# A change to a kernel

A Trainium2 kernel in Tile for eight cores. Each change is traced through the code before it is run; then its result is given, and at the end why.

## The inputs

From the reference program:

~~~python
kernel_name = 'mk_flamingo_gated_d1_seqx_r4_930535'
~~~

The reference program's inputs, by name, type and shape, before any split over the cores:

~~~text
x: bfloat16 [16, 128, 1024]
ctx_4096: bfloat16 [16, 128, 1024]
g_xattn: bfloat16 [1]
g_ffn: bfloat16 [1]
L0_xattn_Wq: bfloat16 [512, 128]
L0_xattn_Wk: bfloat16 [512, 128]
L0_xattn_Wv: bfloat16 [512, 128]
L0_xattn_Wo: bfloat16 [128, 512]
L0_xattn_bo: bfloat16 [128]
L0_xattn_g: bfloat16 [1, 128, 1]
L0_ffn_w_gate: bfloat16 [2752, 1024]
L0_ffn_w_up: bfloat16 [2752, 1024]
L0_ffn_w_down: bfloat16 [1024, 2752]
~~~

## The kernel

This version passes the check below. Parts that the changes do not touch are left out, as marked.

~~~python
import numpy as np
from concourse import mybir
from concourse.masks import make_identity
def input_shard_spec():
    ax = ("core_a", "core_b", "hbm")
    return {
        "x": (ax, None, None),
        "ctx_4096": (ax, None, None),
        "L0_ffn_w_gate": (None, ax),
        "L0_ffn_w_up": (None, ax),
        "L0_ffn_w_down": (ax, None),
    }
F32 = mybir.dt.float32
BF = mybir.dt.bfloat16
ACT = mybir.ActivationFunctionType
ALU = mybir.AluOpType
AX = mybir.AxisListType
EPS = 1e-5
NI = 2752
NJ = 43
# ... lines 21 to 30 left out
        self.by = {}
# ... lines 32 to 34 left out
    def add(self, name, eng, cost, deps, fn, alloc=(), uses=(), boost=0.0):
        opts = eng if isinstance(eng, dict) else {eng: cost}
        d = dict(name=name, opts=opts, deps=list(deps), fn=fn, alloc=list(alloc), uses=list(uses) + [k for k, _ in alloc], boost=boost, prio=0.0)
        assert name not in self.by, name
        self.tasks.append(d)
        self.by[name] = d
# ... lines 41 to 70 left out
        slots = {tag: [0.0] * n for tag, n in self.caps.items()}
# ... lines 72 to 126 left out
def kernel(tc, ins, outs):
# ... lines 128 to 134 left out
    with ExitStack() as es:
        es.enter_context(tc.manual_schedule(engines={ET.PE, ET.Activation, ET.DVE, ET.Pool, ET.SP}))
        P = es.enter_context(tc.sbuf_pool(name="const", bufs=1))
        PS = es.enter_context(tc.psum_pool(name="ps", bufs=1))
        A_cm = tc.sbuf_pool(name="att", bufs=1)
        A = A_cm.__enter__()
        def ps_mm(name="mm"):
            return PS.tile([128, 512], F32, name=name, tag="mm", bufs=2)
        def ps_big(name="big"):
            return PS.tile([128, 1024], F32, name=name, tag="big", bufs=2)
        def ps_tr(name="tr"):
            return PS.tile([128, 1024], BF, name=name, tag="tr", bufs=2)
        nc.scalar.preload_act_table_set("natural_log_exp_and_others")
        ident = P.tile([128, 128], BF, name="ident")
        make_identity(nc, ident[:])
        raw0 = P.tile([128, 11264], BF, name="raw0", tag="u0")
        raw1 = P.tile([128, 11264], BF, name="raw1", tag="u1")
        gu_n = raw0[:, 0:NJ * 128].rearrange("p (j h) -> p j h", h=128)
        wd_n = raw0[:, NJ * 128:NJ * 128 + NI]
        wk_n = raw1[:, 0:512].rearrange("p (t c) -> p t c", c=128)
        wq_n = raw1[:, 512:1024].rearrange("p (t c) -> p t c", c=128)
        wo_n = raw1[:, 1024:1536]
        wv_n = raw1[0:64, 1536:2560].rearrange("p (t c) -> p t c", c=128)
        woT = raw1[0:64, 2560:3584].rearrange("p (t c) -> p t c", c=128)
        junk = raw1[:, 3584:3584 + 2816]
        junk2 = raw1[:, 6400:6400 + NI]
        xs = P.tile([128, 2, 1024], BF, name="xs")
        cs = P.tile([128, 2, 1024], BF, name="cs")
        bo_r = P.tile([1, 128], BF, name="bo_r")
        g_b = P.tile([128, 1], BF, name="g_b")
        gg_b = P.tile([1, 2], BF, name="gg_b")
# ... lines 166 to 173 left out
        nc.sync.dma_start(out=wd_n, in_=wd_d[:, :])
# ... lines 175 to 178 left out
        nc.gpsimd.dma_start(out=bo_r[:], in_=ins["L0_xattn_bo"].rearrange("(o p) -> o p", o=1))
        nc.gpsimd.dma_start(out=g_b[:], in_=ins["L0_xattn_g"].rearrange("a p o -> (a p) o"))
        nc.gpsimd.dma_start(out=gg_b[:, 0:1], in_=ins["g_xattn"].rearrange("(p o) -> p o", o=1))
        nc.gpsimd.dma_start(out=gg_b[:, 1:2], in_=ins["g_ffn"].rearrange("(p o) -> p o", o=1))
        ones = P.tile([128, 128], BF, name="ones")
        nc.vector.memset(ones[:], 1.0)
        ones_f = P.tile([128, 128], F32, name="ones_f")
        nc.vector.memset(ones_f[:], 1.0)
        eps_c = P.tile([128, 1], F32, name="eps_c")
# ... lines 188 to 195 stand in the diff
        nc.vector.memset(halves[:], 0.0)
        nc.vector.memset(halves[0:64, 0:1], 1.0)
        nc.vector.memset(halves[64:128, 1:2], 1.0)
        nc.vector.memset(halves[:, 3:4], 1.0)
        guG = [P.tile([128, 8, gu_cols(a, b)], BF, name=f"guG{i}", tag=f"guG{i}") for i, (a, b) in enumerate(GU_CHUNKS)]
        mine_s = P.tile([1, 4], F32, name="mine_s")
        every_s = P.tile([1, 8, 4], F32, name="every_s")
        guT = P.tile([128, 22, 2, 128], BF, name="guT", tag="guT")
        dT = P.tile([128, 22, 128], BF, name="dT")
        nc.gpsimd.memset(dT[64:128, 21, :], 0.0)
        guf2 = guT[:].rearrange("p t g m -> p (t g m)")
        df = dT[:].rearrange("p t m -> p (t m)")
# ... lines 208 to 210 left out
        wqT = P.tile([128, 512], BF, name="wqT")
        wkT = P.tile([128, 512], BF, name="wkT")
        U = P.tile([128, 8, 128], BF, name="U")
        x2T = P.tile([128, 2, 8, 128], BF, name="x2T")
        acc = P.tile([128, 4], F32, name="acc")
        acc3 = P.tile([128, 4], F32, name="acc3")
        nc.vector.memset(acc3[:], 0.0)
        scl = P.tile([128, 4], F32, name="scl")
        rcp = P.tile([128, 4], F32, name="rcp")
        sums = P.tile([128, 4], F32, name="sums")
        coef = P.tile([128, 1], F32, name="coef")
        tg = P.tile([128, 2], F32, name="tg")
        cf = P.tile([128, 3], F32, name="cf")
        cff = cf[:, 2:3]
        guf = raw0[:, 0:NJ * 128]
# ... lines 226 to 232 stand in the diff
        def ev(n=1024):
            return {"ACT": 0.025 + 0.00086 * n, "DVE": 0.06 + 0.00053 * n}
        def cp(e, dst, srcap):
            if e == "ACT":
                nc.scalar.copy(dst, srcap)
            else:
                nc.vector.tensor_copy(dst, srcap)
        def small_w(nm, src, dst):
            def pe(e):
                T["t" + nm] = pt = ps_tr()
                for t in range(4):
                    nc.tensor.transpose(pt[:, t * 128:(t + 1) * 128], src[:, t, :], ident[:])
            K.add(nm + "tr", "PE", 512, [nm], pe, alloc=[("t" + nm, "tr")])
            K.add(nm + "T", ev(512), 0, [nm + "tr"], lambda e: cp(e, dst[:], T["t" + nm][:, 0:512]), uses=["t" + nm])
        small_w("wk", wk_n, wkT)
        small_w("wq", wq_n, wqT)
        def wo_pe(e):
            T["two"] = pt = ps_tr()
            for h in range(8):
                nc.tensor.transpose(pt[0:64, h * 128:(h + 1) * 128], wo_n[:, h * 64:(h + 1) * 64], ident[:])
        K.add("wotr", "PE", 1024, ["small"], wo_pe, alloc=[("two", "tr")])
        K.add("woT", ev(1024), 0, ["wotr"], lambda e: cp(e, woT.rearrange("p h c -> p (h c)"), T["two"][0:64, :]), uses=["two"])
        def u_pe(hh):
            def f(e):
                T["pu%d" % hh] = pu = ps_mm("pu")
                for h in range(4):
                    nc.tensor.matmul(pu[:, h * 128:(h + 1) * 128], lhsT=wv_n[:, hh * 4 + h, :], rhs=woT[:, hh * 4 + h, :], start=True, stop=True)
            return f
        for hh in range(2):
# ... lines 262 to 280 stand in the diff
                n = 128 if j < 21 else 64
# ... lines 282 to 290 stand in the diff
        K.add("ps", "PE", 200, ["sadd"], f_ps, alloc=[("ps", "mm")])
        K.add("mine", "DVE", 0.07, ["ps"], lambda e: nc.vector.tensor_copy(mine_s[:], T["ps"][0:1, 0:4]), uses=["ps"])
        def f_bs(e):
            inc = cc.remote_dma_broadcast_einops(every_s[:], mine_s[:], remote_sem=S[0], repeat="R p f -> S p R f")
            cc.wait_inc(S[0], inc, acquire=[every_s[:]])
        K.add("bs", "Pool", 0.05, ["mine"], f_bs)
        K.add("bsl", "LNK", 3.0, ["bs"], lambda e: None)
        def f_ps2(e):
            T["ps2"] = p = ps_mm("p_s2")
            nc.tensor.matmul(p[:, 0:32], lhsT=ones_f[0:1, :], rhs=every_s[:].rearrange("p r f -> p (r f)"), start=True, stop=True)
        K.add("ps2", "PE", 250, ["bsl"], f_ps2, alloc=[("ps2", "mm")])
        def f_rcp(e):
            nc.vector.tensor_reduce(out=sums[:], in_=T["ps2"][:, 0:32].rearrange("p (r f) -> p f r", f=4), axis=AX.X, op=ALU.add)
            nc.vector.tensor_scalar(scl[:], sums[:], 1.0 / (NI * 1024), None, ALU.mult)
            nc.vector.tensor_scalar(rcp[:], scl[:], EPS, None, ALU.add)
            nc.vector.reciprocal(rcp[:], rcp[:])
        K.add("rcp", "DVE", 0.8, ["ps2"], f_rcp, uses=["ps2"])
        def f_g1(e):
            T["pg"] = p = ps_mm("p_g")
            nc.tensor.matmul(p[:, 0:2], lhsT=ones[0:1, :], rhs=gg_b[:], start=True, stop=True)
        K.add("g1", "PE", 150, ["gg"], f_g1, alloc=[("pgt", "mm")])
        K.add("g2", "ACT", 0.06, ["g1"], lambda e: nc.scalar.activation(tg[:], T["pg"][:, 0:2], ACT.Exp, scale=2.0), uses=["pgt"])
        def f_g3(e):
            nc.vector.tensor_scalar(tg[:], tg[:], 1.0, None, ALU.add)
            nc.vector.reciprocal(tg[:], tg[:])
            nc.vector.tensor_scalar(tg[:], tg[:], -2.0, 1.0, ALU.mult, ALU.add)
            nc.vector.scalar_tensor_tensor(coef[:], tg[:, 0:1], float(np.sqrt(128.0)), g_b[:], ALU.mult, ALU.mult)
        K.add("g3", "DVE", 0.8, ["g2"], f_g3)
        def f_cf(e):
            nc.vector.tensor_tensor(cf[:, 0:1], scl[:, 0:1], scl[:, 1:2], ALU.mult)
            nc.vector.tensor_tensor(cf[:, 1:2], cf[:, 0:1], scl[:, 2:3], ALU.mult)
            nc.vector.tensor_tensor(cf[:, 2:3], cf[:, 1:2], tg[:, 1:2], ALU.mult)
        K.add("cf", "DVE", 0.5, ["rcp", "g3"], f_cf)
        def quant(v, g, e="DVE"):
            vi = v.bitcast(I16)
            eng = nc.gpsimd if e == "Pool" else nc.vector
            eng.tensor_scalar(vi, v, rcp[:, g:g + 1], -1.0, ALU.mult, ALU.max)
            eng.tensor_scalar(v, vi, 1.0, None, ALU.min)
        for i, (a, b) in enumerate(GU_CHUNKS):
            bb = min(b, 21)
            for g in range(2):
                nm = "w%d%d" % (i, g)
                def pe(e, nm=nm, a=a, bb=bb, g=g):
                    T[nm] = pt = ps_tr()
                    for j in range(bb - a):
                        nc.tensor.transpose(pt[:, j * 128:(j + 1) * 128], gu_n[:, g * 21 + a + j, :], ident[:])
                def evf(e, nm=nm, a=a, bb=bb, g=g):
# ... lines 338 to 344 stand in the diff
                    T["wr"] = pt = ps_tr()
                    nc.tensor.transpose(pt[:, 0:128], gu_n[:, 42, :], ident[:])
                K.add("wrtr", "PE", 128, ["rem"], per, alloc=[("wr", "tr")])
                K.add("wrev", ev(128), 0, ["wrtr"], lambda e: cp(e, guT[:, 21, 0, :], T["wr"][:, 0:128]), uses=["wr"])
                def qr(e):
                    for g in range(2):
                        quant(guT[:, 21, 0, g * 64:(g + 1) * 64], g)
                K.add("wrq", "DVE", 0.6, ["wrev", "rcp"], qr)
                qd.append("wrq")
# ... lines 354 to 359 left out
            K.add("snd%d" % i, "Pool", 0.05, qd + (["snd%d" % (i - 1)] if i else ["bs"]), snd)
            K.add("lnk%d" % i, "LNK", 10.0, ["snd%d" % i], lambda e: None)
        DTR = [(0, 6), (6, 11), (11, 17), (17, 22)]
        for k, (a, b) in enumerate(DTR):
            def pe(e, k=k, a=a, b=b):
                T["d%d" % k] = pt = ps_tr()
                for t in range(a, min(b, 21)):
                    nc.tensor.transpose(pt[:, (t - a) * 128:(t - a + 1) * 128], wdv[:, t, :], ident[:])
                if b == 22:
                    nc.tensor.transpose(pt[0:64, 512:640], wd_n[:, 2688:2752], ident[:])
            def evf(e, k=k, a=a, b=b):
                bb = min(b, 21)
                cp(e, dT[:, a:bb, :].rearrange("p t m -> p (t m)"), T["d%d" % k][:, 0:(bb - a) * 128])
                if b == 22:
# ... lines 374 to 380 stand in the diff
        dG = [None, None]
        ccs = {}
        def d_snd(e):
            for i, (a, b) in enumerate(D_CHUNKS):
                dG[i] = P.tile([128, 8, (b - a) * 128], BF, name=f"dG{i}", tag=f"u{i}")
            cm = tc.collective(replica_groups=GROUPS, shared_outs=[g[:] for g in dG], sems=2)
            c2 = cm.__enter__()
            for i, (a, b) in enumerate(D_CHUNKS):
                inc = c2.remote_dma_broadcast_einops(dG[i][:], df[:, a * 128:b * 128], remote_sem=c2.sems[i], repeat="R p f -> S p R f")
                c2.wait_inc(c2.sems[i], inc, acquire=[dG[i][:]])
            cm.__exit__(None, None, None)
        K.add("dsnd", "Pool", 0.1, ["snd3", "lnk2", "sd", "U0", "U1"] + ["d%dq" % k for k in range(4)] + ["w%d%dev" % (i, g) for i in range(4) for g in range(2)], d_snd)
        K.add("dl0", "LNK", 9.5, ["dsnd", "lnk3"], lambda e: None)
        K.add("dl1", "LNK", 9.5, ["dl0"], lambda e: None)
        def att(b):
            cb = cs[:, b, :]
            xb = xs[:, b, :]
            p = "b%d" % b
            R = {}
            def N(s):
                return p + s
            dctx, dx = ("ctx0", "x0") if b == 0 else ("ctx1", "x1d")
            def f(e):
                R["tc"] = pt = ps_tr()
# ... lines 405 to 410 stand in the diff
            K.add(N("ce"), ev(), 0, [N("ct")], f, uses=[N("tc"), N("ctxT")])
            for t in range(4):
                def k1(e, t=t):
                    R["pk", t] = pk = ps_big("pk")
                    for i in range(2):
                        n0 = (2 * t + i) * 128
                        nc.tensor.matmul(pk[:, i * 512:(i + 1) * 512], lhsT=cb[:, n0:n0 + 128], rhs=wkT[:], start=True, stop=True)
                def ke(e, t=t):
                    if t == 0:
                        R["kT"] = A.tile([128, 8, 512], BF, name="kT")
                    nc.scalar.activation(R["kT"][:, 2 * t:2 * t + 2, :].rearrange("p i o -> p (i o)"), R["pk", t][:], ACT.Exp)
                def k3(e, t=t):
                    if t == 0:
                        R["pT"] = ps_mm("pT")
                    for i in (2 * t, 2 * t + 1):
                        nc.tensor.matmul(R["pT"][:], lhsT=R["ctxT"][:, i, :], rhs=R["kT"][:, i, :], start=i == 0, stop=i == 7)
                s = str(t)
                K.add(N("k1" + s), "PE", 1024, ["wkT", dctx] + ([N("k1%d" % (t - 1))] if t else []), k1, alloc=[(N("pk" + s), "big")])
                K.add(N("ke" + s), "ACT", 0.91, [N("k1" + s)] + ([N("ke%d" % (t - 1))] if t else []), ke, uses=[N("pk" + s)] + ([N("kT_")] if t else []), alloc=[] if t else [(N("kT_"), "kT")])
                K.add(N("k3" + s), "PE", 1024, [N("ke" + s), N("ce")] + ([N("k3%d" % (t - 1))] if t else []), k3,
                      uses=[N("kT_"), N("ctxT")] + ([N("pT")] if t else []), alloc=[] if t else [(N("pT"), "mm")])
            def f(e):
                R["pks"] = ps_mm("pks")
                for t in range(4):
                    for i in range(8):
# ... lines 436 to 442 stand in the diff
                nc.vector.tensor_scalar(R["kr"][:], R["kr"][:], 0.125, None, ALU.mult)
            K.add(N("kr"), "DVE", 0.45, [N("ks")], f, uses=[N("pks")])
            def f(e):
                R["TT"] = A.tile([128, 512], BF, name="TT")
                cp(e, R["TT"][:], R["pT"][:])
            K.add(N("TT"), {"ACT": 0.48, "DVE": 0.6}, 0, [N("k33")], f, uses=[N("pT")], alloc=[(N("TTt"), "TT")])
            def f_M(pM):
                for h in range(8):
                    o = (h % 2) * 64
                    nc.tensor.matmul(pM[o:o + 64, (h // 2) * 128:(h // 2 + 1) * 128], lhsT=R["TT"][:, h * 64:(h + 1) * 64], rhs=U[:, h, :], start=True, stop=True)
            def f_MT(pM):
                nc.vector.tensor_tensor(R["MT"][:], pM[:, 0:512].rearrange("p (t c) -> p t c", t=4), R["kr"][:].unsqueeze(2).to_broadcast([128, 4, 128]), ALU.mult)
            def f(e):
                R["pM"] = ps_mm("pM")
                f_M(R["pM"])
            K.add(N("M"), "PE", 700, [N("TT"), "U0", "U1"], f, uses=[N("TTt")], alloc=[(N("pM"), "mm")])
            def f(e):
                R["MT"] = A.tile([128, 4, 128], BF, name="MT")
                f_MT(R["pM"])
            K.add(N("MT"), "DVE", 0.6, [N("M"), N("kr")], f, uses=[N("pM")], alloc=[(N("MTt"), "MT")])
            def bn(nm):
                def f(e, hf):
                    if hf == 0:
                        R["st" + nm] = A.tile([128, 2, 6], F32, name="st_" + nm, tag="st", bufs=2)
                    nc.vector.bn_stats(R["st" + nm][:, hf, :], xb[:, hf * 512:(hf + 1) * 512])
                return f
            def agg(nm):
                def f(e):
                    R["mv" + nm] = A.tile([128, 2], F32, name="mv_" + nm, tag="mv", bufs=2)
                    nc.vector.bn_aggr(R["mv" + nm][:], R["st" + nm][:].rearrange("p a b -> p (a b)"))
                return f
            def rst(nm):
                def f(e):
                    R["rs" + nm] = rs = A.tile([128, 1], F32, name="rs_" + nm, tag="rs", bufs=2)
                    nc.scalar.activation(rs[:], R["mv" + nm][:, 1:2], ACT.Ln, bias=eps_c[:])
                    nc.scalar.activation(rs[:], rs[:], ACT.Exp, scale=-0.5)
                return f
            bna = bn("a")
            K.add(N("bna"), "DVE", 1.2, [dx], lambda e: (bna(e, 0), bna(e, 1)))
            K.add(N("aga"), "DVE", 0.1, [N("bna")], agg("a"))
            K.add(N("rsa"), "ACT", 0.4, [N("aga")], rst("a"))
            def f(e):
                R["xn"] = A.tile([128, 1024], BF, name="xn")
                nc.vector.tensor_scalar(R["xn"][:], xb, R["mva"][:, 0:1], R["rsa"][:], ALU.subtract, ALU.mult)
            K.add(N("xn"), "DVE", 0.46, [N("rsa")], f, alloc=[(N("xnt"), "xn")])
            for g in range(4):
                def q1(e, g=g):
                    R["pq", g] = pq = ps_big("pq")
                    for i in range(2):
# ... lines 492 to 501 stand in the diff
                def en(e, g=g):
                    eng = nc.gpsimd if e == "Pool" else nc.vector
                    eng.tensor_tensor(R["e", g][:], R["e", g][:], R["s", g][:].unsqueeze(2).to_broadcast([128, 16, 64]), ALU.mult)
                def et(e, g=g):
                    if g % 2 == 0:
                        R["eT", g // 2] = A.tile([128, 4, 4, 128], BF, name="eT", bufs=2)
                    R["te", g] = pt = ps_tr()
                    ptv = pt[:].rearrange("p (t i m) -> p t i m", t=4, i=2)
                    env = R["e", g][:].rearrange("p (i h) d -> p i (h d)", i=2)
                    for i in range(2):
                        for t in range(4):
                            nc.tensor.transpose(ptv[:, t, i, :], env[:, i, t * 128:(t + 1) * 128], ident[:])
                def ee(e, g=g):
                    hf = g // 2
                    k = (g % 2) * 2
                    cp(e, R["eT", hf][:, :, k:k + 2, :], R["te", g][:].rearrange("p (t i m) -> p t i m", t=4, i=2))
                s = str(g)
# ... lines 519 to 525 stand in the diff
            def f(e):
                R["bad"] = P.tile([128, 2], F32, name="bad", bufs=2)
                R["bj"] = P.tile([128, 68], F32, name="bj", bufs=2)
                nc.vector.tensor_scalar(R["bj"][:], R["sm"][:], HI, 0.0, ALU.is_gt, ALU.add, accum_out=R["bad"][:, 0:1])
                nc.vector.tensor_scalar(R["bj"][:], R["sm"][:], LO, 0.0, ALU.is_lt, ALU.add, accum_out=R["bad"][:, 1:2])
            K.add(N("gd1"), "DVE", 0.4, [N("qs%d" % g) for g in range(4)] + [N("kr")], f)
            def f(e):
                R["pb"] = ps_mm("pb")
                nc.tensor.matmul(R["pb"][0:1, 0:2], lhsT=ones_f[:, 0:1], rhs=R["bad"][:], start=True, stop=True)
            K.add(N("gd2"), "PE", 200, [N("gd1")], f, alloc=[(N("pb"), "mm")])
            def f(e):
                R["fl"] = P.tile([1, 1], mybir.dt.int32, name="fl", bufs=2)
# ... lines 538 to 555 stand in the diff
                    for i in range(8):
                        nc.tensor.matmul(pT[:, t * 128:(t + 1) * 128], lhsT=R["ctxT"][:, i, :], rhs=kt[:, i, :], start=i == 0, stop=i == 7)
                nc.vector.tensor_copy(R["TT"][:], pT)
                nc.vector.reciprocal(R["kr"][:], sc[:, 4:8])
                nc.vector.tensor_scalar(R["kr"][:], R["kr"][:], 0.125, None, ALU.mult)
                f_M(X1)
                f_MT(X1)
                dq = ke[:].bitcast(F32).rearrange("p (h d) -> p h d", d=64)
# ... lines 564 to 571 stand in the diff
                    nc.vector.tensor_reduce(out=sc[:, 16:24], in_=ev3, axis=AX.X, op=ALU.add)
                    nc.vector.reciprocal(sc[:, 16:24], sc[:, 16:24])
                    nc.vector.tensor_tensor(ev3, ev3, sc[:, 16:24].unsqueeze(2).to_broadcast([128, 8, 64]), ALU.mult)
# ... lines 575 to 596 stand in the diff
                def o2(e, hf=hf):
# ... lines 598 to 631 stand in the diff
            t["boost"] += 300.0
        att(1)
        outv = out.rearrange("(r b) c n -> c r b n", b=2)
        def ffn(b):
            p = "f%d" % b
            R = {}
            for t in range(22):
                m = 128 if t < 21 else 64
                ci = next(i for i, (a, bb) in enumerate(GU_CHUNKS) if a <= t < bb)
                a = GU_CHUNKS[ci][0]
                pr, k = t // 2, t % 2
                def gu(e, t=t, m=m, ci=ci, a=a, pr=pr, k=k):
                    if k == 0:
                        R["pg", pr] = ps_mm("pg").rearrange("p (t g m) -> p t g m", t=2, g=2)
                    if t == 0 and b == 1:
                        inter[1] = P.tile([128, 22, 128], BF, name="inter1", tag="guT")
                    pg = R["pg", pr]
                    for g in range(2):
                        c0 = (t - a) * 256 + g * m
                        for hc in range(8):
                            nc.tensor.matmul(pg[0:m, k, g, :], lhsT=guG[ci][:, hc, c0:c0 + m], rhs=x2T[:, b, hc, :], start=hc == 0, stop=hc == 7)
                key = p + "pg%d" % pr
                K.add(p + "gu%d" % t, "PE", 2048, ["b%dxe" % b, "lnk%d" % ci] + ([p + "gu%d" % (t - 1)] if t else []), gu,
                      uses=[key] if k else [], alloc=[] if k else [(key, "mm")])
                if k == 0:
                    continue
                def gs(e, pr=pr):
                    R["gs", pr] = P.tile([128, 2, 128], F32, name="gs", bufs=2)
                    if pr < 10:
                        nc.scalar.copy(R["gs", pr][:], R["pg", pr][:, :, 0, :])
                    else:
                        for kk, mm in enumerate((128, 64)):
                            nc.scalar.copy(R["gs", pr][0:mm, kk, :], R["pg", pr][0:mm, kk, 0, :])
                def mul(e, pr=pr):
                    dst = inter[b]
                    if pr < 10:
                        nc.vector.tensor_tensor(dst[:, 2 * pr:2 * pr + 2, :], R["gs", pr][:], R["pg", pr][:, :, 1, :], ALU.mult)
                    else:
                        for kk, mm in enumerate((128, 64)):
                            nc.vector.tensor_tensor(dst[0:mm, 2 * pr + kk, :], R["gs", pr][0:mm, kk, :], R["pg", pr][0:mm, kk, 1, :], ALU.mult)
                K.add(p + "gs%d" % pr, "ACT", 0.27, [p + "gu%d" % t], gs, uses=[key], alloc=[(p + "gst%d" % pr, "gs")])
                K.add(p + "mu%d" % pr, "DVE", 0.34, [p + "gs%d" % pr], mul, uses=[key, p + "gst%d" % pr])
            def enter(e):
                if b == 0:
                    A_cm.__exit__(None, None, None)
                    T["L"] = es.enter_context(tc.sbuf_pool(name="late", bufs=1, reuse_waits="tile"))
                    R["yG"] = T["L"].tile([128, 2, 8, 512], BF, name="yG0")
                else:
                    R["yG"] = P.tile([128, 2, 8, 512], BF, name="yG1", tag="guG0")
# ... lines 681 to 683 left out
            for hf in range(2):
# ... lines 685 to 695 left out
                            nc.tensor.matmul(R["py", hf][:], lhsT=inter[b][0:m, t, :],
                                             rhs=dG[ci][0:m, hf * 4:hf * 4 + 4, (t - a) * 128:(t - a + 1) * 128],
                                             start=t == 0, stop=t == 21)
# ... lines 699 to 701 left out
                def yy(e, hf=hf, sl=sl):
                    R["ysb", hf] = T["L"].tile([128, 512], BF, name="ysb", bufs=2)
                    nc.vector.scalar_tensor_tensor(R["ysb", hf][:], R["py", hf][:], cff, xs[:, b, sl], ALU.mult, ALU.add)
                def sn(e, hf=hf, sl=sl):
                    yG, c3 = R["yG"], R["cc"]
                    inc = c3.remote_dma_broadcast_einops(yG[:, hf, :, :], R["ysb", hf][:], remote_sem=c3.sems[hf], repeat="R p f -> S p R f")
# ... lines 708 to 717 left out
~~~

## The check

Each version is built for the chip and then run in the instruction-level simulator with its race detector on. The run must end, and the outputs must be finite and agree with the reference within bounds. A version can fail by a data race, a semaphore race, a deadlock, NaN or inf, wrong values, a read of memory that it has not written, or a refusal by the build. The simulator fills memory that was never written with NaN and refuses most reads of bytes that still belong to an earlier tile. Tile gives a tile its slot at its first write; tiles of one tag take their slots in the order in which the code first writes them, while other ready work may be reordered; a deadlock over slots is found when the kernel is built. The race detector takes semaphore waits and drains, with what follows from them, as order. Queue order serves between TensorE's matmuls and transposes, except in the row-tile case below; on another engine it does not order a compute instruction's write after an earlier compute instruction's read, whatever the distance. It also counts as data races, when nothing orders them, two engines on one PSUM bank and 32-partition quadrant, reads included; two matmuls from different row tiles of one tiling mode into one bank and quadrant; and two Pool instructions in which different Q7 cores both read or both write the same 16 partitions, the cores being counted from each operand's start partition. A wait on an engine's compute instruction covers its earlier compute instructions. Most reads of SBUF or PSUM bytes last written under another tensor's name are refused, padding included.

## Change 1, to the kernel above

~~~diff
--- before.py
+++ after.py
@@ -188,8 +188,6 @@
         nc.vector.memset(eps_c[:], EPS)
         ln_c = P.tile([128, 1], F32, name="ln_c")
         nc.vector.memset(ln_c[:], float(10.0 * np.log(2.0)))
-        ones_r = P.tile([1, 512], BF, name="ones_r")
-        nc.vector.memset(ones_r[:], 1.0)
         tiny_c = P.tile([128, 1], F32, name="tiny_c")
         nc.vector.memset(tiny_c[:], 1e-26)
         halves = P.tile([128, 4], BF, name="halves")
@@ -226,7 +224,7 @@
         wdv = wd_n[:, 0:2688].rearrange("h (q j) -> h j q", j=21)
         inter = [None, None]
         inter[0] = P.tile([128, 22, 128], BF, name="inter0")
-        K = Sched({"mm": 2, "big": 2, "tr": 2, "ctxT": 1, "ke": 1, "kT": 1, "xn": 1, "mxT": 2, "e": 2, "eT": 2, "sq": 1, "rn": 1, "z": 1, "TT": 1, "MT": 1, "gs": 2, "ysb": 2})
+        K = Sched({"mm": 2, "big": 2, "tr": 2, "ctxT": 1, "ke": 1, "kT": 1, "xn": 1, "mxT": 2, "e": 3, "eT": 2, "sq": 1, "rn": 1, "z": 2, "TT": 1, "MT": 1, "gs": 2, "ysb": 2})
         for n, t in (("wk", 3.0), ("ctx0", 3.5), ("x0", 4.2), ("wq", 3.8), ("gate", 7.1), ("up", 9.9), ("rem", 9.9), ("down", 12.6), ("ctx1", 13.5), ("x1d", 14.3), ("small", 7.0), ("gg", 14.0)):
             K.data(n, t)
         T = {}
@@ -262,19 +260,25 @@
             K.add("U%dpe" % hh, "PE", 512, ["woT"], u_pe(hh), alloc=[("pu%d" % hh, "mm")])
             K.add("U%d" % hh, {"ACT": 0.48, "DVE": 0.6}, 0, ["U%dpe" % hh],
                   lambda e, hh=hh: cp(e, U[:, hh * 4:hh * 4 + 4, :].rearrange("p h c -> p (h c)"), T["pu%d" % hh][:]), uses=["pu%d" % hh])
-        K.add("sg", "ACT", 2.45, ["gate"], lambda e: nc.scalar.activation(junk[:, 0:21 * 128], guf[:, 0:21 * 128], ACT.Abs, accum_out=acc3[:, 0:1]))
         U16 = mybir.dt.uint16
-        absu = raw1[:, 3584:3584 + 2816]
-        absd = raw1[:, 6400:6400 + NI]
+        absg = raw1[:, 3584:3584 + 2688]
+        absu = raw1[:, 6272:6272 + 2816]
+        absd = raw1[:, 3584:3584 + NI]
         def bits(dst, src):
             nc.vector.tensor_scalar(dst.bitcast(U16), src.bitcast(U16), 0x7FFF, None, ALU.bitwise_and)
-        K.add("au", "DVE", 1.0, ["up", "rem"], lambda e: bits(absu, guf[:, 21 * 128:43 * 128]))
-        K.add("ad", "DVE", 0.95, ["down"], lambda e: bits(absd, wd_n))
+        K.add("ag", "DVE", 0.82, ["gate"], lambda e: bits(absg, guf[:, 0:21 * 128]))
+        K.add("au", "DVE", 0.85, ["up", "rem"], lambda e: bits(absu, guf[:, 21 * 128:43 * 128]))
+        K.add("ad", "DVE", 0.85, ["down", "sg"], lambda e: bits(absd, wd_n))
+        def f_sg(e):
+            T["sum"] = p = ps_mm("p_sum")
+            for j in range(21):
+                nc.tensor.matmul(p[:, 4:5], lhsT=absg[:, j * 128:(j + 1) * 128], rhs=ones[:, 0:1], start=j == 0, stop=j == 20)
+        K.add("sg", "PE", 600, ["ag"], f_sg, alloc=[("sumt", "mm")])
         def f_su(e):
-            T["sum"] = p = ps_mm("p_sum")
+            p = T["sum"]
             for j in range(22):
                 nc.tensor.matmul(p[:, 0:2], lhsT=absu[:, j * 128:(j + 1) * 128], rhs=(halves[:, 2:4] if j < 21 else halves[:, 0:2]), start=j == 0, stop=j == 21)
-        K.add("su", "PE", 600, ["au"], f_su, alloc=[("sumt", "mm")])
+        K.add("su", "PE", 600, ["au", "sg"], f_su, uses=["sumt"])
         def f_sd(e):
             p = T["sum"]
             for k, j in enumerate([0, 21] + list(range(1, 21))):
@@ -282,9 +286,9 @@
                 nc.tensor.matmul(p[0:n, 2:3], lhsT=absd[:, j * 128:j * 128 + n], rhs=ones[:, 0:1], start=k == 0, stop=k == 21)
         K.add("sd", "PE", 600, ["ad", "su"], f_sd, uses=["sumt"])
         def f_sadd(e):
-            nc.vector.tensor_tensor(acc3[:, 0:1], acc3[:, 0:1], T["sum"][:, 0:1], ALU.add)
-            nc.vector.tensor_copy(acc3[:, 1:3], T["sum"][:, 1:3])
-        K.add("sadd", "DVE", 0.2, ["sg", "sd"], f_sadd, uses=["sumt"])
+            nc.vector.tensor_copy(acc3[:, 0:3], T["sum"][:, 0:3])
+            nc.vector.tensor_tensor(acc3[:, 0:1], acc3[:, 0:1], T["sum"][:, 4:5], ALU.add)
+        K.add("sadd", "DVE", 0.2, ["sd"], f_sadd, uses=["sumt"])
         def f_ps(e):
             T["ps"] = p = ps_mm("p_s")
             nc.tensor.matmul(p[0:1, 0:4], lhsT=ones_f[:, 0:1], rhs=acc3[:], start=True, stop=True)
@@ -338,7 +342,7 @@
                     cp(e, guT[:, a:bb, g, :], T[nm][:, 0:(bb - a) * 128].rearrange("p (j m) -> p j m", m=128))
                 K.add(nm + "tr", "PE", (bb - a) * 128, ["up" if g else "gate"], pe, alloc=[(nm, "tr")])
                 K.add(nm + "ev", ev((bb - a) * 128), 0, [nm + "tr"], evf, uses=[nm])
-                K.add(nm + "q", {"DVE": 0.25 + 0.00055 * (bb - a) * 128, "Pool": 0.3 + 0.0024 * (bb - a) * 128} if i >= 2 else {"DVE": 0.25 + 0.00055 * (bb - a) * 128}, 0, [nm + "ev", "rcp"], lambda e, a=a, bb=bb, g=g: quant(guT[:, a:bb, g, :], g, e))
+                K.add(nm + "q", {"DVE": 0.25 + 0.00055 * (bb - a) * 128}, 0, [nm + "ev", "rcp"], lambda e, a=a, bb=bb, g=g: quant(guT[:, a:bb, g, :], g, e))
             qd = ["w%d0q" % i, "w%d1q" % i]
             if b == 22:
                 def per(e):
@@ -374,7 +378,7 @@
                     cp(e, dT[0:64, 21, :], T["d%d" % k][0:64, 512:640])
             K.add("d%dtr" % k, "PE", (b - a) * 128, ["down"], pe, alloc=[("d%d" % k, "tr")])
             K.add("d%dev" % k, ev((b - a) * 128), 0, ["d%dtr" % k], evf, uses=["d%d" % k])
-            K.add("d%dq" % k, {"DVE": 0.25 + 0.00055 * (b - a) * 128, "Pool": 0.3 + 0.0024 * (b - a) * 128}, 0, ["d%dev" % k, "rcp"], lambda e, a=a, b=b: quant(df[:, a * 128:b * 128], 2, e))
+            K.add("d%dq" % k, {"DVE": 0.25 + 0.00055 * (b - a) * 128}, 0, ["d%dev" % k, "rcp"], lambda e, a=a, b=b: quant(df[:, a * 128:b * 128], 2, e))
         for t in K.tasks:
             if t["name"][0] == "d":
                 t["boost"] -= 200.0
@@ -405,6 +409,7 @@
                 R["ctxT"] = A.tile([128, 8, 128], BF, name="ctxT")
                 for i in range(8):
                     nc.tensor.transpose(pt[:, i * 128:(i + 1) * 128], cb[:, i * 128:(i + 1) * 128], ident[:])
+            R["sm"] = P.tile([128, 68], F32, name="sm", bufs=2)
             K.add(N("ct"), "PE", 1024, [dctx], f, alloc=[(N("tc"), "tr"), (N("ctxT"), "ctxT")])
             def f(e):
                 cp(e, R["ctxT"][:].rearrange("p a b -> p (a b)"), R["tc"][:])
@@ -436,7 +441,6 @@
                         nc.tensor.matmul(R["pks"][:, t:t + 1], lhsT=R["kT"][:, i, t * 128:(t + 1) * 128], rhs=ones[:, 0:1], start=i == 0, stop=i == 7)
             K.add(N("ks"), "PE", 1000, [N("ke3")], f, uses=[N("kT_")], alloc=[(N("pks"), "mm")])
             def f(e):
-                R["sm"] = P.tile([128, 68], F32, name="sm", bufs=2)
                 R["kr"] = A.tile([128, 4], F32, name="kr", bufs=2)
                 nc.vector.tensor_copy(R["sm"][:, 64:68], R["pks"][:, 0:4])
                 nc.vector.reciprocal(R["kr"][:], R["sm"][:, 64:68])
@@ -492,10 +496,10 @@
                         n0 = (g * 2 + i) * 128
                         nc.tensor.matmul(pq[:, i * 512:(i + 1) * 512], lhsT=R["xn"][:, n0:n0 + 128], rhs=wqT[:], start=True, stop=True)
                 def qe(e, g=g):
-                    R["e", g] = A.tile([128, 16, 64], BF, name="e", bufs=2)
+                    R["e", g] = A.tile([128, 16, 64], BF, name="e", bufs=3)
                     nc.scalar.activation(R["e", g][:].rearrange("p h d -> p (h d)"), R["pq", g][:], ACT.Exp)
                 def qs(e, g=g):
-                    R["s", g] = s = A.tile([128, 16], F32, name="s", bufs=2)
+                    R["s", g] = s = A.tile([128, 16], F32, name="s", bufs=4)
                     so = R["sm"][:, g * 16:(g + 1) * 16]
                     nc.vector.tensor_reduce(out=so, in_=R["e", g][:], axis=AX.X, op=ALU.add)
                     nc.vector.reciprocal(s[:], so)
@@ -519,7 +523,7 @@
                 pr = str(g - 1)
                 K.add(N("q1" + s), "PE", 1024, [N("xn"), "wqT"] + ([N("q1" + pr)] if g else (["b0o11"] if b else [])), q1, uses=[N("xnt")], alloc=[(N("pq" + s), "big")])
                 K.add(N("qe" + s), "ACT", 0.91, [N("q1" + s)], qe, uses=[N("pq" + s)], alloc=[(N("e" + s), "e")])
-                K.add(N("qs" + s), "DVE", 1.43, [N("qe" + s), N("kr")], qs)
+                K.add(N("qs" + s), "DVE", 1.43, [N("qe" + s)], qs)
                 K.add(N("en" + s), {"Pool": 1.85, "DVE": 1.135} if b == 0 else {"DVE": 1.135}, 0, [N("qs" + s)], en)
                 K.add(N("et" + s), "PE", 1024, [N("en" + s)], et, uses=[N("e" + s)], alloc=[(N("te" + s), "tr")] + ([] if g % 2 else [(N("eT%d" % (g // 2)), "eT")]))
                 K.add(N("ee" + s), ev(), 0, [N("et" + s)] + ([N("ee" + pr)] if g % 2 else []), ee, uses=[N("te" + s), N("eT%d" % (g // 2))])
@@ -538,18 +542,34 @@
                 with nc.allow_low_precision("integer count"):
                     nc.vector.tensor_reduce(out=R["fl"][:], in_=R["pb"][0:1, 0:2], axis=AX.X, op=ALU.add)
             K.add(N("gd3"), "DVE", 0.1, [N("gd2")], f, uses=[N("pb")])
+            def f_o1(po, hf):
+                nc.tensor.matmul(po[:, 0:512], lhsT=bo_r[:], rhs=ones[0:1, 0:1].to_broadcast([1, 512]), start=True, stop=False)
+                for t in range(4):
+                    nc.tensor.matmul(po[:, 0:512], lhsT=R["MT"][:, t, :], rhs=R["eT", hf][:, t, :, :].rearrange("p i m -> p (i m)"), start=False, stop=t == 3)
+            def f_le(po, rn):
+                nc.scalar.activation(rn[:], po, ACT.Ln, scale=float(2.0 ** 20), bias=tiny_c[:])
+                nc.scalar.activation(rn[:], rn[:], ACT.Exp, scale=-0.5, bias=ln_c[:])
+            def f_z(po, rn, hf):
+                nc.vector.scalar_tensor_tensor(R["z", hf][:], rn[:], 1e12, po[:, 0:512], ALU.min, ALU.mult)
             def slow():
-                X1, X2 = ps_big("fb1"), ps_big("fb2")
-                X2b = X2[:].bitcast(BF)
-                pT = X2[:, 512:1024]
-                ke = A.tile([128, 1024], BF, name="fke", tag="e", bufs=2)
-                kt = A.tile([128, 8, 128], BF, name="fkt", tag="e", bufs=2)
-                sc = A.tile([128, 64], F32, name="fsc")
+                X1b, X2b, pT = ps_tr("fb1"), ps_tr("fb2"), ps_mm("fb3")
+                X1, X2 = X1b[:].bitcast(F32), X2b[:].bitcast(F32)
+                pT = pT[:]
+                ke = A.tile([128, 1024], BF, name="fke", tag="e", bufs=3)
+                kt = A.tile([128, 8, 128], BF, name="fkt", tag="e", bufs=3)
+                sc = P.tile([128, 32], F32, name="fsc")
                 for t in range(4):
-                    for hf in range(2):
-                        nc.tensor.matmul(X1[:, hf * 512:(hf + 1) * 512], lhsT=wkT[:, t * 128:(t + 1) * 128], rhs=cb[:, hf * 512:(hf + 1) * 512], start=True, stop=True)
-                    nc.vector.tensor_reduce(out=sc[:, 0:1], in_=X1[:], axis=AX.X, op=ALU.max, negate=True)
-                    nc.scalar.activation(ke[:], X1[:], ACT.Exp, bias=sc[:, 0:1], accum_out=sc[:, 4 + t:5 + t])
+                    for ps in range(2):
+                        for hf in range(2):
+                            nc.tensor.matmul(X1, lhsT=wkT[:, t * 128:(t + 1) * 128], rhs=cb[:, hf * 512:(hf + 1) * 512], start=True, stop=True)
+                            if ps == 0:
+                                nc.vector.tensor_reduce(out=sc[:, hf:hf + 1], in_=X1, axis=AX.X, op=ALU.max)
+                            else:
+                                nc.scalar.activation(ke[:, hf * 512:(hf + 1) * 512], X1, ACT.Exp, bias=sc[:, 2:3], accum_out=sc[:, hf:hf + 1])
+                        if ps == 0:
+                            nc.vector.tensor_tensor(sc[:, 2:3], sc[:, 0:1], sc[:, 1:2], ALU.max)
+                            nc.vector.tensor_scalar(sc[:, 2:3], sc[:, 2:3], -1.0, None, ALU.mult)
+                    nc.vector.tensor_tensor(sc[:, 4 + t:5 + t], sc[:, 0:1], sc[:, 1:2], ALU.add)
                     for i in range(8):
                         nc.tensor.transpose(X2b[:, i * 128:(i + 1) * 128], ke[:, i * 128:(i + 1) * 128], ident[:])
                     nc.vector.tensor_copy(kt[:].rearrange("p i m -> p (i m)"), X2b[:, 0:1024])
@@ -564,8 +584,8 @@
                 e = kt[:].rearrange("p i m -> p (i m)")[:, 0:512]
                 ev3 = e.rearrange("p (h d) -> p h d", d=64)
                 for i in range(8):
-                    pq = X1[:, 0:512].rearrange("p (h d) -> p h d", d=64)
-                    nc.tensor.matmul(X1[:, 0:512], lhsT=R["xn"][:, i * 128:(i + 1) * 128], rhs=wqT[:], start=True, stop=True)
+                    pq = X1.rearrange("p (h d) -> p h d", d=64)
+                    nc.tensor.matmul(X1, lhsT=R["xn"][:, i * 128:(i + 1) * 128], rhs=wqT[:], start=True, stop=True)
                     nc.vector.tensor_reduce(out=sc[:, 8:16], in_=pq, axis=AX.X, op=ALU.max)
                     nc.vector.tensor_tensor(dq, pq, sc[:, 8:16].unsqueeze(2).to_broadcast([128, 8, 64]), ALU.subtract)
                     nc.scalar.activation(ev3, dq, ACT.Exp)
@@ -575,22 +595,25 @@
                     for t in range(4):
                         nc.tensor.transpose(X2b[:, t * 128:(t + 1) * 128], e[:, t * 128:(t + 1) * 128], ident[:])
                     nc.vector.tensor_copy(R["eT", i // 4][:, :, i % 4, :], X2b[:, 0:512].rearrange("p (t m) -> p t m", t=4))
+                sq2 = A.tile([128, 512], BF, name="sq")
+                rn2 = A.tile([128, 512], F32, name="rn")
+                for hf in range(2):
+                    f_o1(X1, hf)
+                    nc.scalar.activation(sq2[:], X1, ACT.Square)
+                    nc.tensor.matmul(X2, lhsT=ones[:], rhs=sq2[:], start=True, stop=True)
+                    f_le(X2, rn2)
+                    f_z(X1, rn2, hf)
             def f(e):
                 fl = nc.values_load(R["fl"][0:1, 0:1], engines=[ET.PE, ET.Activation, ET.DVE], min_val=0, max_val=1 << 20)
                 with tc.If(fl > 0):
                     slow()
-            K.add(N("if"), "IF", 0.1, [N("gd3"), N("MT"), N("ctxgone") if False else N("MT")] + [N("ee%d" % g) for g in range(4)], f,
-                  uses=[N("xnt"), N("ctxT"), N("TTt"), N("MTt"), N("eT0"), N("eT1")],
-                  alloc=[(N("x1"), "big"), (N("x2"), "big"), (N("fe1"), "e"), (N("fe2"), "e")])
             bnb = bn("b")
             for hf in range(2):
                 sl = slice(hf * 512, (hf + 1) * 512)
                 s = str(hf)
                 def o1(e, hf=hf):
                     R["po", hf] = po = ps_big("po")
-                    nc.tensor.matmul(po[:, 0:512], lhsT=bo_r[:], rhs=ones_r[:], start=True, stop=False)
-                    for t in range(4):
-                        nc.tensor.matmul(po[:, 0:512], lhsT=R["MT"][:, t, :], rhs=R["eT", hf][:, t, :, :].rearrange("p i m -> p (i m)"), start=False, stop=t == 3)
+                    f_o1(po, hf)
                 def sq(e, hf=hf):
                     R["sq", hf] = A.tile([128, 512], BF, name="sq")
                     nc.scalar.activation(R["sq", hf][:], R["po", hf][:, 0:512], ACT.Square)
@@ -598,34 +621,40 @@
                     nc.tensor.matmul(R["po", hf][:, 512:1024], lhsT=ones[:], rhs=R["sq", hf][:], start=True, stop=True)
                 def le(e, hf=hf):
                     R["rn", hf] = rn = A.tile([128, 512], F32, name="rn")
-                    nc.scalar.activation(rn[:], R["po", hf][:, 512:1024], ACT.Ln, scale=float(2.0 ** 20), bias=tiny_c[:])
-                    nc.scalar.activation(rn[:], rn[:], ACT.Exp, scale=-0.5, bias=ln_c[:])
+                    f_le(R["po", hf][:, 512:1024], rn)
                 def zz(e, hf=hf):
-                    R["z", hf] = A.tile([128, 512], BF, name="z")
-                    nc.vector.scalar_tensor_tensor(R["z", hf][:], R["rn", hf][:], 1e12, R["po", hf][:, 0:512], ALU.min, ALU.mult)
+                    R["z", hf] = A.tile([128, 512], BF, name="z", bufs=2)
+                    f_z(R["po", hf], R["rn", hf], hf)
                 def x1(e, hf=hf, sl=sl):
                     nc.vector.scalar_tensor_tensor(xb[:, sl], R["z", hf][:], coef[:], xb[:, sl], ALU.mult, ALU.add)
-                K.add(N("o1" + s), "PE", 2560, [N("if")], o1, uses=[N("eT" + s), N("MTt")], alloc=[(N("po" + s), "big")])
+                K.add(N("o1" + s), "PE", 2560, [N("ee%d" % (2 * hf)), N("ee%d" % (2 * hf + 1)), N("MT")], o1, uses=[N("eT" + s), N("MTt")], alloc=[(N("po" + s), "big")])
                 K.add(N("sq" + s), "ACT", 0.5, [N("o1" + s)], sq, uses=[N("po" + s)], alloc=[(N("sqt" + s), "sq")])
                 K.add(N("o2" + s), "PE", 512, [N("sq" + s)], o2, uses=[N("po" + s), N("sqt" + s)])
                 K.add(N("le" + s), "ACT", 1.25, [N("o2" + s)], le, uses=[N("po" + s)], alloc=[(N("rnt" + s), "rn")])
                 K.add(N("z" + s), "DVE", 0.67, [N("le" + s)], zz, uses=[N("po" + s), N("rnt" + s)], alloc=[(N("zt" + s), "z")])
-                K.add(N("x1" + s), "DVE", 0.67, [N("z" + s), "g3"], x1, uses=[N("zt" + s)])
+                K.add(N("x1" + s), "DVE", 0.67, [N("if"), "g3"], x1, uses=[N("zt" + s)])
                 K.add(N("bnb" + s), "DVE", 0.6, [N("x1" + s)] + ([N("bnb0")] if hf else []), lambda e, hf=hf: bnb(e, hf))
+            K.add(N("if"), "IF", 0.1, [N("gd3"), N("z0"), N("z1")], f,
+                  uses=[N("xnt"), N("ctxT"), N("TTt"), N("MTt"), N("eT0"), N("eT1"), N("zt0"), N("zt1")],
+                  alloc=[(N("x1"), "tr"), (N("x2"), "tr"), (N("x3"), "mm"), (N("fe1"), "e"), (N("fe2"), "e"), (N("rnt2"), "rn"), (N("sqt2"), "sq")])
             K.add(N("agb"), "DVE", 0.1, [N("bnb1")], agg("b"))
             K.add(N("rsb"), "ACT", 0.4, [N("agb")], rst("b"))
             def f(e):
-                R["x2"] = A.tile([128, 1024], BF, name="x2")
-                nc.vector.tensor_scalar(R["x2"][:], xb, R["mvb"][:, 0:1], R["rsb"][:], ALU.subtract, ALU.mult)
-            K.add(N("x2"), "DVE", 0.46, [N("rsb")], f, alloc=[(N("x2t"), "ke")])
-            def f(e):
-                R["tx"] = pt = ps_tr()
-                for i in range(8):
-                    nc.tensor.transpose(pt[:, i * 128:(i + 1) * 128], R["x2"][:, i * 128:(i + 1) * 128], ident[:])
-            K.add(N("xt"), "PE", 1024, [N("x2")], f, uses=[N("x2t")], alloc=[(N("tx"), "tr")])
-            K.add(N("xe"), ev(), 0, [N("xt")], lambda e: cp(e, x2T[:, b, :, :].rearrange("p i m -> p (i m)"), R["tx"][:]), uses=[N("tx")])
+                R["x2"] = R["eT", 1][:].rearrange("p a b c -> p (a b c)")[:, 0:1024]
+                nc.vector.tensor_scalar(R["x2"], xb, R["mvb"][:, 0:1], R["rsb"][:], ALU.subtract, ALU.mult)
+            K.add(N("x2"), "DVE", 0.46, [N("rsb")], f, uses=[N("eT1")])
+            for h2 in range(2):
+                def xt(e, h2=h2):
+                    R["tx", h2] = pt = ps_tr()
+                    for i in range(4):
+                        k = h2 * 4 + i
+                        nc.tensor.transpose(pt[:, i * 128:(i + 1) * 128], R["x2"][:, k * 128:(k + 1) * 128], ident[:])
+                K.add(N("xt%d" % h2), "PE", 512, [N("x2")], xt, uses=[N("eT1")], alloc=[(N("tx%d" % h2), "tr")])
+                K.add(N("xe%d" % h2), ev(512), 0, [N("xt%d" % h2)],
+                      lambda e, h2=h2: cp(e, x2T[:, b, h2 * 4:h2 * 4 + 4, :].rearrange("p i m -> p (i m)"), R["tx", h2][:, 0:512]), uses=[N("tx%d" % h2)])
+            K.add(N("xe"), "NOP", 0.0, [N("xe0"), N("xe1")], lambda e: None)
         for t in K.tasks:
-            t["boost"] += 400.0 if t["name"] in ("sg", "au", "ad", "su", "sd", "sadd", "ps", "mine", "bs", "ps2", "rcp") else (100.0 if t["name"] in ("g1", "g2", "g3", "cf") else 250.0)
+            t["boost"] += 400.0 if t["name"] in ("ag", "sg", "au", "ad", "su", "sd", "sadd", "ps", "mine", "bs", "ps2", "rcp") else (305.0 if t["name"][:2] in ("wo", "wk", "wq", "U0", "U1") else 100.0 if t["name"] in ("g1", "g2", "g3", "cf") else 250.0)
         n0 = len(K.tasks)
         att(0)
         for t in K.tasks[n0:]:
~~~

### Trace

1. Hunks in order.
   - `ones_r` goes.
   - Scheduler caps `e` 2→3 and `z` 1→2.
   - Gate abs-sum moves from ACT to DVE `ag` plus PE `sg`; `absg/absu/absd` get new ranges in `raw1`. `sg` opens the `mm` bank `sumt`, and `sadd` adds column 4.
   - `quant` tasks lose Pool as an option.
   - `sm` is created in `att`'s body.
   - `e` gets 3 bufs, `s` 4; `qs` drops `kr`.
   - `f_o1`, `f_le` and `f_z` are factored out; `slow` uses two `tr` tiles and one `mm` tile, `fsc` in `P`, and recomputes z.
   - `if` moves after z and before `x1`.
   - `x2` lives in `eT` 1; `xt`/`xe` split in halves; a `NOP` task joins them; boosts change.

2. `ones_r`. The printed reader was `o1`, now `ones[0:1, 0:1].to_broadcast([1, 512])`. The moving operand is one partition and a zero step of 512 along the row; the partition comes from dim 0, as the Trainium skill's SBUF page demands. `ones` is memset to 1.0 in bf16, like `bo_r`. The product is the same 128×512 bias.

3. `raw1` ranges in columns.
   - `absg` is 3584..6272, `absu` is 6272..9088, and `absd` is 3584..6336 (2752 long). The tile ends at 11264, and `woT` ends at 3584.
   - So `absd` overlaps `absg` entirely and `absu` in 6272..6336, 64 columns.
   - Does `ad` destroy `absu` block 0 before `su` reads it? `ad` depends on `["down", "sg"]`, which does not include `su`.
   - The task times decide the emission order. `up` and `rem` come at 9.9 and `au` costs 0.85, so about 10.75; `su` is a short PE task with boost 400. `down` comes at 12.6, so `ad` cannot be placed before then.
   - Even a 1.2 µs `bna` ahead of `au` leaves `su` startable near 12. `sg` is ready near 7.1+0.82=7.9, when `pT` holds one `mm` slot and the other serves short tasks.
   - With `su` emitted first, the later DVE write is a WAR on the same tile, which Tile's access history orders with a semaphore. The overlap is fragile, but the printed times keep it in order.

4. The sum bank.
   - `sg` runs j=0..20 into `p[:, 4:5]`, start at 0 and stop at 20. `su` then starts in `p[:, 0:2]`, clearing written-bits of the bank but not data, as the Trainium skill's PSUM page states. Column 4's group is finished, so its value stays.
   - `sd` depends on `su`: k=0 is j=0 with n=128 and a start; k=1 is j=21 with n=64; the last is j=20. No two groups are open together.
   - `sadd` copies columns 0..2, all written on 128 partitions, then adds column 4. Column 0 holds the remainder's gate half through `halves[:, 0:2]`, so the total is complete. Each DVE instruction has one PSUM tensor input.
   - `sumt` is allocated at `sg` and last used at `sadd`; `su` takes `T["sum"]` after `sg`.

5. `quant` with only DVE. `opts` has one key and `e` arrives as "DVE". `rcp` remains a dependency.

6. `sm`. Two tiles for two slots, created when tasks are listed. Columns 0..63 come from four `qs`, 64..67 from `kr`. `gd1` waits on all four `qs` and `kr`, so its read of 68 columns is fully written. `MT` still depends on `kr`. `s` has four slots for four groups, so they need not recycle within one batch.

7. `slow`, PSUM. `ps_tr` is 1024 bf16, 2 KiB; its fp32 view is `[128, 512]`, one bank. Does every user fit 512 columns? The `wkT` matmul covers 512 per `hf`, `f_M` 512, the q matmul 512, `f_o1` 512, and the `X2` sum 512. `X2b` takes eight transposes of 128 bf16, exactly 1024. `pT` has a bank of its own; its four column groups are consecutive. Views stay under the same tile's name.

8. `slow`, max and exp. Pass 0: `hf`=0 and 1 fill `sc[:,0:1]` and `sc[:,1:2]`; their max is negated in `sc[:,2:3]`. Pass 1 recomputes each half, with `accum_out` reusing columns 0 and 1; their sum goes to 4+t, last column 7. Later columns are 8..23, inside 32. `fsc` is first written by the reduce. Each read follows a write of that column.

9. `slow`, tail. After `f_MT(X1)` and the eight q tiles, `f_o1(X1, hf)` reads `MT` and `eT`, both rewritten; ACT squares into `sq2`; PE sums into `X2`; `f_le` writes `rn2`; `f_z` overwrites `R["z", hf]`. `if` depends on `z0` and `z1`, so those tiles exist, and `zt0/zt1` are in its `uses`. `x1` now depends on `if` and reads the corrected z.

10. Could slots lock up? `if` takes two `tr`, one `mm`, two `e`, one `rn` and one `sq`. Batch 1's `xn`, `ctxT`, `TT` and `MT` wait for batch 0's `if`, so batch 1 holds no `e`, `pT` or `eT` beforehand; its `pk`, `pks` and `kT` uses need nothing from `if`. `rnt1` is freed at `z1`, `sqt1` at `o21`. Holders of `mm` and `tr` drain on their own: `sumt` through `sadd`, transposes through copies. No cycle appears.

11. Closure of `f`: is the one passed to `if` still the `values_load` function? The `hf` loop defines `o1, sq, o2, le, zz, x1` and no `f`, so it is. `x1` names `if` before it is added; `add` only stores names. The resolver's lines are left out.

12. `x2` in `eT` 1: 4·4·128=2048 columns, first 1024 used contiguously. The earlier readers, `o11` and `slow`, precede `if`, then `x1`, `bnb`, `agb`, `rsb`, `x2`. `eT1` is listed in `uses` by `x2`, `xt0` and `xt1`, so batch 1's third `et` cannot take the slot earlier. `xt` halves take k=0..3 and 4..7; `xe` halves write `x2T` 0:4 and 4:8. `xe` keeps its name for `gu`.

13. `"NOP"` as an engine: the Sched lines are left out, so acceptance of that name cannot be read; `LNK` and `IF` show that non-engine names exist.

14. Space: `e` adds 2 KiB, `z` 1 KiB, `s` 128 bytes; `x2` returns 2 KiB and `ones_r` 1 KiB. Near zero; closed.

15. Forecast: no certain fault is found. The riskiest access is `absd` over `absu` columns 6272..6336; the arrival `("down", 12.6)` against `au` at 9.9, together with the tracked WAR, closes it. The remaining doubt is the unseen scheduler. A pass is expected.

Verdict before the run: it passes the check (chance of passing: 73 in 100).

### Result

The version passed the check.

## Why change 1 passed

A near version deadlocked:

~~~text
concourse.bass_interp.DeadlockException: Deadlock detected!
Tile s_1027 (needed by I-1029, InstReciprocal from kernel.py::507) is waiting for a slot of tag 's' (without tag= or offset=, a tile's tag is its name) of pool 'att' (bufs=2); all of that tag's slots are held by s_1005, s_990.
Tile e_1069 (needed by I-1070, InstActivation from kernel.py::502) is waiting for a slot of tag 'e' (without tag= or offset=, a tile's tag is its name) of pool 'att' (bufs=3); all of that tag's slots are held by e_1000, e_976, e_993.
If the tiles on a line above must be live at the same time, raise bufs= for their tag or give some of them another tag.
[cut]
~~~

From that version to this one (the hunks that bear on the fault; 7 others are left out):

~~~diff
--- before.py
+++ after.py
@@ -502,5 +500,5 @@
                     nc.scalar.activation(R["e", g][:].rearrange("p h d -> p (h d)"), R["pq", g][:], ACT.Exp)
                 def qs(e, g=g):
-                    R["s", g] = s = A.tile([128, 16], F32, name="s", bufs=2)
+                    R["s", g] = s = A.tile([128, 16], F32, name="s", bufs=4)
                     so = R["sm"][:, g * 16:(g + 1) * 16]
                     nc.vector.tensor_reduce(out=so, in_=R["e", g][:], axis=AX.X, op=ALU.add)
~~~

The riskiest place is tag `s`. The change raises `e` to three slots, so three groups can be past `qe` at once, and drops `N("kr")` from the deps of `qs`. `s` is not in the caps given to `Sched`, so the schedule does not count it. The line that holds is `s = A.tile([128, 16], F32, name="s", bufs=4)`: each live `s` belongs to a group whose `e` is not freed until `et`, after `en`, so at most three are live.

The near version has `bufs=3` for `e` and `bufs=2` for `s`. Its message shows both `s` slots held by s_1005 and s_990, the reciprocal of `qs` waiting for s_1027, and all three `e` slots held. The `s` holders free only when their `en` reads them. Likely an `en` stands behind that reciprocal on DVE; the message does not name it, and its end is cut. The fourth `e` waits in consequence.

The kernel before the change had two of each, so two live `e` bounded `s`. The deciding rule stands in the check, and the message shows it at work: a tile needs a free slot of its tag at first write. Raising `s` alone was not run.

On a chip. No chip run of this version is shown, and a pass in the simulator leaves that open.

The trace in hindsight. The forecast was right. Step 6 touched the deciding line, but its reason, "four slots for four groups", covers one batch; across batches the bound is three live `e` tiles. Step 10's cycle search left out `s`, and step 15 ranked `absd` riskiest.

Step 10 is false in "`pk`, `pks` and `kT` uses need nothing from `if`": `k3` uses `kT_` and depends on `ce`, whose `ctxT` has cap 1 and is held through batch 0's `if`. It is harmless, since `if` allocates no `kT`. Step 12 says that `slow` precedes `if`; it runs inside `if`, which still leaves it before `x1` and `x2`.

Step 3 rested on estimated times and a guess that "`pT` holds one `mm` slot"; steps 11 and 13 rested on left-out Sched lines. The pass settles that `NOP` is accepted and that `ad` did no harm in this schedule.

To carry over. When a change lets more iterations of a hand-scheduled loop be live by raising one tag's slots, check every other tile of the same iteration that the schedule's caps do not count, such as `s` here, against the new number of live iterations.
